# A change to a kernel

A Trainium2 kernel in raw Bass. Each change is traced through the code before it is run; then its result is given, and at the end why.

## The inputs

From the reference program:

~~~python
kernel_name = 'mk_seq_postln_d1_jaxref_r8_44db34'
~~~

The reference program's inputs, by name, type and shape:

~~~text
L0_attn_hidden_states: float32 [2, 1024, 512]
L0_attn_up_w: float32 [128, 512]
L0_attn_gate_w: float32 [128, 512]
L0_attn_local_point: float32 [128]
L0_attn_local_approx_output: float32 [512, 128]
L0_attn_fuse_weight: float32 [512, 128, 6]
L0_attn_discount_factor: float32 [6]
L0_attn_ffn_gate_w: float32 [1248, 512]
L0_attn_ffn_up_w: float32 [1248, 512]
L0_attn_ffn_down_w: float32 [512, 1248]
L0_ffn_c1_w: float32 [16, 512]
L0_ffn_c2_w: float32 [1792, 16]
L0_ffn_w1: float32 [1792, 512]
L0_ffn_w2t: float32 [1792, 512]
~~~

## The kernel

This version passes the check below. Parts that the changes do not touch are left out, as marked.

~~~python
from contextlib import ExitStack, contextmanager
import concourse.bass as bass
from concourse import mybir
F32 = mybir.dt.float32
F16 = mybir.dt.float16
BF16 = mybir.dt.bfloat16
I32 = mybir.dt.int32
U8 = mybir.dt.uint8
ALU = mybir.AluOpType
ACT = mybir.ActivationFunctionType
AX = mybir.AxisListType
P = 128
TOKENS, H, S, G = 2048, 512, 128, 6
F1, F2, RANK, SPARSITY = 1248, 1792, 16, 32
THD, EPS = 2.5, 1e-5
KC = H // P
GT = 512
GROUPS = TOKENS // GT
TPG = GT // P
C1 = -(-F1 // P)
C2 = F2 // P
U1, U2 = C1 // 2, C2 // 2
BLOCKS = F2 // SPARSITY
COPIES = P // RANK
PICK_COLS = 448
PICKS = F2 // PICK_COLS
PB = PICK_COLS // SPARSITY
BPC = P // SPARSITY
# ... lines 29 to 31 left out
AUX_AT = W2_AT + C2 * W2_SLOT
AUX_WORDS = 2048
W1_AT = AUX_AT + AUX_WORDS
BIG_WORDS = W1_AT + C1 * W1_SLOT
TERMS = G + 1
RING = 3
XT_AT = W2_AT
FUSE_AT = XT_AT + 2 * KC * GT
UG_AT = FUSE_AT + (TERMS + 1) * H
TERM_AT = UG_AT + KC * 2 * S
UNUSED_AT = TERM_AT + TERMS * GT
assert UNUSED_AT + TPG * H <= W1_AT - W1_SLOT
TOP = 13
X1_SCALE = 2.0 ** 9
HID_SCALE = 2.0 ** -17
CONST_COLS = 5 + SPARSITY + P
PEAK_PARTS = (2, 3, 5, 7, 9, 10, 11)
PEAK_X1, PEAK_W1, PEAK_W2 = 2, GROUPS + 1, GROUPS + 2
SPREAD_TILES = GROUPS * TPG + 1
class Steps:
    def __init__(self, engine, sem):
        self.engine, self.sem, self.base, self.n = engine, sem, 0, 0
    def did(self, instruction):
        instruction.then_inc(self.sem, 1)
        self.n += 1
    def settle(self):
        self.engine.wait_ge(self.sem, self.base + self.n)
    @contextmanager
    def loop(self, start, end, per):
        base, n = self.base, self.n
        with self.engine.Fori(start, end) as i:
            self.base, self.n = base + n + (i - start) * per, 0
            yield i
            assert self.n == per, (self.n, per)
        self.base, self.n = base, n + (end - start) * per
def program(nc, x, x_t, ug_t, point, discount, fuse_t, w1_all, c1_t, c2_rep, w2_all, consts, out):
    ctx = ExitStack()
    with ctx:
        def sb(name, shape, dt):
            return ctx.enter_context(nc.sbuf_tensor(name, shape, dt))
        def sem(name):
            return ctx.enter_context(nc.semaphore(name))
# ... lines 74 to 113 left out
        def words(at, n):
            return big32[:, at:at + n]
# ... lines 116 to 118 left out
        def fuse_part(m, part):
            at = 2 * (FUSE_AT + m * H) + part * H
            return big16[:, at:at + H]
        def term_part(m, part, a=0, n=GT):
            at = 2 * (TERM_AT + m * GT) + part * GT + a
            return big16[:, at:at + n]
# ... lines 125 to 128 left out
        def w1_part(s, k, part):
            at = 2 * W1_AT + k * 2 * H + part * H
            return lambda a, n: big16[:, bass.ds(s * (2 * W1_SLOT) + (at + a), n)]
        def w2_part(c, k, part):
            at = 2 * W2_AT + k * 2 * H + part * H
            return lambda a, n: big16[:, bass.ds(c * (2 * W2_SLOT) + (at + a), n)]
        def x_part16(g, part, kc, a=0, n=GT):
            return xs[:, bass.ds(g * (2 * KC * GT) + ((part * KC + kc) * GT + a), n)]
        act32 = [work32[:, j * GT:(j + 1) * GT] for j in range(2)]
        def act_part(pair, j, part, a=0, n=GT):
            return work[:, bass.ds((pair % 2) * (4 * GT) + (4 * GT + (2 * j + part) * GT + a), n)]
        def spare_x(g, a, n):
            return xs[:, g * 2 * KC * GT + a:g * 2 * KC * GT + a + n]
# ... lines 142 to 156 left out
        def spread(g, c):
            at = 2 * (W1_AT + 7 * W1_SLOT) + c * GT
            return big16[:, bass.ds((g % 2) * (-8 * W1_SLOT) + at, GT)]
        spread_rows = nc.dram_tensor("spread_rows", [BLOCKS, SPREAD_TILES * P], F16).ap()
        def bank(name):
            return ctx.enter_context(nc.psum_tensor(name, [P, 512], F32))
# ... lines 163 to 209 left out
        def added(phase, g, t):
            return TPG * (1 + GROUPS * phase) + TPG * g + (t + 1)
        act_passed, vector_passed, tensor_passed = sem("act_passed"), sem("vector_passed"), sem("tensor_passed")
        FUSE_LOADS = ((0, 2), (2, 4), (4, 6), (6, TERMS))
        def u_bank(g):
            return (pa, pick_a)[g % 2]
        def delta_bank(g):
            return (pb, pick_b)[g % 2]
        def apart(engine, passed):
            engine.sem_inc(passed, 1)
        block = ctx.enter_context(nc.Block())
        @block.sync
        def _(sp):
            def load_first(kc):
                sp.dma_start(ug[:, kc * 2 * S:(kc + 1) * 2 * S], ug_t[:, kc * 2 * S:(kc + 1) * 2 * S]).then_inc(ug_in[kc], 16)
                sp.dma_start(xt[0][:, kc * GT:(kc + 1) * GT], x_t[:, kc, 0:GT]).then_inc(xt_in[0][kc], 16)
            def load_xt(g, pieces=range(KC)):
                for kc in pieces:
                    sp.dma_start(xt[g % 2][:, kc * GT:(kc + 1) * GT], x_t[:, kc, g * GT:(g + 1) * GT]).then_inc(xt_in[g][kc], 16)
            def load_fuse(i):
                m0, m1 = FUSE_LOADS[i]
                sp.dma_start(words(FUSE_AT + (m0 + 1) * H, (m1 - m0) * H), fuse_t[:, m0 * H:m1 * H]).then_inc(fuse_in[i], 16)
# ... lines 232 to 245 left out
            def load_w1(i):
                sp.dma_start(w1_raw[:, i * half:(i + 1) * half], w1_all[:, i * half:(i + 1) * half]).then_inc(w1_in[i], 16)
# ... lines 248 to 262 left out
            def store_turned(i):
                sp.wait_ge(turned_copied, i + 1)
                sp.dma_start(spread_rows[:, i * P:(i + 1) * P], turned).then_inc(spread_out, 16)
            def turned_stored(i):
                sp.wait_ge(spread_out, 16 * (i + 1))
                sp.sem_inc(turned_free, 1)
            def turn_x1(i):
                g, t = i // TPG, i % TPG
                sp.wait_ge(x1_lo, i + 1)
                for part in range(2):
                    at = (g * 2 + part) * KC * GT
                    dst = xs[:, at:at + KC * GT].rearrange("p (k t) -> p k t", k=KC)[:, :, t * P:(t + 1) * P]
                    sp.dma_start(dst, x1_part[part], transpose=True).then_inc(x1_turned, 16)
            def x1_arrived(i):
                sp.wait_ge(x1_turned, 32 * (i + 1))
                sp.sem_inc(x1t_ready, 1)
            def send(i, nxt=True):
                store_turned(i)
                if nxt:
                    turn_x1(i + 1)
                turned_stored(i)
                if nxt:
                    x1_arrived(i + 1)
            def load_spread(g):
                at = 2 * (W1_AT + 7 * W1_SLOT) - (g % 2) * 8 * W1_SLOT
                dst = big16[:, at:at + C2 * GT].rearrange("p (c t) -> p c t", c=C2)
                src = spread_rows[:, (g * TPG + 1) * P:((g + 1) * TPG + 1) * P].rearrange("(c b) t -> b c t", b=BPC)
                for b in range(BPC):
                    sp.dma_start(dst[b * SPARSITY:(b + 1) * SPARSITY, :, :],
                                 src[b:b + 1, :, :].broadcast_to([SPARSITY, C2, GT])).then_inc(spread_in[g], 16)
            def store_rows(g):
                sp.wait_ge(rows_out, TPG * (g + 1))
                sp.dma_start(out[g * GT:(g + 1) * GT, :].rearrange("(t p) m -> p t m", p=P),
                             rows[:, g * TPG:(g + 1) * TPG, :]).then_inc(out_done, 16)
            LAST = GROUPS - 1
# ... lines 298 to 328 left out
        def _(pe):
            def split_product(dst, weights, g, between=None):
                apart(pe, tensor_passed)
                for kc in range(KC):
                    for wp, xp in ((0, 0), (0, 1), (1, 0)):
                        mm = nc.tensor.matmul(dst[:, :], weights(wp)(kc * P, P), x_part16(g, xp, kc),
                                              start=(kc == 0 and wp == xp), stop=(kc == KC - 1 and wp == 1))
                    if between is not None:
                        between(kc)
                return mm
            def second_product(pair, j, weights, first, last, done=None, free=None):
                for t in range(TPG):
                    if free is not None:
                        pe.wait_ge(banks_added, free(t))
                    if t == 0 or free is not None:
                        apart(pe, tensor_passed)
                    for ap, wp in ((0, 0), (0, 1), (1, 0)):
                        mm = nc.tensor.matmul(acc[t][:, :], act_part(pair, j, ap, t * P, P), weights(wp)(0, H),
                                              start=(first and ap == wp), stop=(last and ap == 1))
                    if done is not None:
                        mm.then_inc(done, 1)
            ug_v = ug.rearrange("p (k s) -> p k s", k=KC)
            def peaks(i, parts, dst):
                pe.wait_ge(max_part, PEAK_PARTS[i])
                if i == 0:
                    pe.wait_ge(const_in, 16)
                for c, part in enumerate(parts):
                    mm = nc.tensor.matmul(dst[:, c * P:(c + 1) * P], part.broadcast_to([P, P]), ident32, start=True, stop=True)
                mm.then_inc(peak_ready, 1)
            def group_peaks(g, m):
                if g == 0 and m == 5:
                    return
                elif g == 0 and m is None:
                    pe.wait_ge(terms_ready, G)
                    peaks(1, [t_part[:, 1:2]], delta_bank(0))
                elif g == 0 and m == G:
                    peaks(PEAK_X1, [x_part[:, 1:2], c1_part], u_bank(0))
                elif g and m == (0, 5, 4, 4)[g]:
                    pe.wait_ge(terms_ready, min(g + 1, GROUPS - 1) * G)
                    if g + 1 < GROUPS:
# ... lines 369 to 419 left out
            for g in range(GROUPS):
                if g == 0:
                    both_products(1, [(part, kc) for kc in range(KC) for part in range(2)])
                elif g + 1 < GROUPS:
                    up_and_delta(g + 1)
                taylor(g)
# ... lines 426 to 441 left out
            def turn_winner(i, dst):
                pe.wait_ge(winner_ready, i + 1)
                nc.tensor.transpose(dst[:, :].bitcast(F16)[:, H:H + P],
                                    winner[:, bass.ds(((i + 1) % 2) * P, P)], ident16[:, :]).then_inc(winner_turned, 1)
            def turn_z(tile, dst):
                pe.wait_ge(z_cut, tile + 1)
                nc.tensor.transpose(dst[:, :].bitcast(BF16)[:, 0:P], z_split, ident_bf[:, :])
                turn_winner(tile, dst)
            def scores(tile, k, dst):
                if k == 0:
                    pe.wait_ge(z_stacked, tile + 1)
                    pe.wait_ge(turned_copied, tile + 1)
                elif k == 1:
                    pe.wait_ge(score_used, tile * PICKS + 4)
                else:
                    pe.wait_ge(score_used, tile * PICKS + (PICKS + k - 1))
                nc.tensor.matmul(dst[:, 0:PICK_COLS], z_stack, c2_stack[:, k * PICK_COLS:(k + 1) * PICK_COLS],
                                 start=True, stop=True).then_inc(score_ready, 1)
            def unit1(g, u, tile=None, own=None, start=False, converted=False, after_gate=None):
                for j in range(2):
                    n = g * C1 + u * 2 + j
                    s = (C1 - 1 - j) - u * 2
                    if not (start and j == 0):
                        pe.wait_ge(silu_ready, n)
                    if converted:
                        pe.wait_ge(w1_lo, 3 * n + 1)
                    split_product(pa, lambda part: w1_part(s, 0, part), g,
                                  z_product(tile, *own, pick_a) if tile is not None and j == 0 else None).then_inc(gate_ready, 1)
                    if after_gate is not None and j == 0:
                        after_gate()
                    if tile is not None and j == 1:
                        scores(tile, 0, pick_a)
                        scores(tile, 1, pick_b)
                    if not (start and j == 0):
                        pe.wait_ge(swiglu_ready, n)
                    if converted:
                        pe.wait_ge(w1_lo, 3 * n + 2)
                    split_product(pb, lambda part: w1_part(s, 1, part), g).then_inc(up_ready, 1)
                    if tile is not None:
                        if j == 0:
                            turn_z(tile, pick_a)
                        else:
                            scores(tile, 2, pick_a)
            def down(g, u, kind, scored=None):
                before = g * U1 + u - 1
                for j in range(2):
                    m = before * 2 + j
                    slot = (C1 - 1 - j) - (u - 1) * 2 if kind != "last" else 1 - j
                    pe.wait_ge(act_lo, m + 1)
                    first, last = kind == "first" and j == 0, kind == "last" and j == 1
                    second_product(before, j, lambda part: w1_part(slot, 2, part), first, last,
                                   done=down_ready if last else None,
                                   free=(lambda t: added(1, g - 1, t)) if first else None)
                    if j == 0 and scored is not None:
                        scores(scored, 3, pick_b)
            def group1(g):
                def t(u):
                    return (g - 1) * TPG + (u - 1)
                unit1(g, 1)
                down(g, 1, "first")
                with pe.Fori(2, U1) as u:
                    unit1(g, u, t(u - 1), (g - 1, u - 2))
                    down(g, u, "middle", t(u - 1))
            pe.wait_ge(xlo_ready, 1)
            pe.wait_ge(u_copied, GROUPS)
            pe.wait_ge(delta_ready, GROUPS)
            for u in range(U1):
                unit1(0, u, start=(u == 0), converted=True,
                      after_gate=(lambda: peaks(PEAK_W2, [w_part[:, 2:3]], pick_b)) if u == U1 - 1 else None)
                if u == 1:
                    pe.wait_ge(sum_copied, GROUPS * TPG)
                if u:
                    pe.wait_ge(w1_lo, 3 * 2 * u)
                    down(0, u, "first" if u == 1 else "middle")
            pe.wait_ge(c1_lo, 1)
            pe.wait_ge(c2_stacked, 1)
            pe.wait_ge(xlo_ready, GROUPS)
            unit1(1, 0)
            down(1, 0, "last")
            with pe.Fori(1, GROUPS - 1) as g:
                group1(g)
                unit1(g + 1, 0, g * TPG - 1, (g - 1, TPG - 1))
                down(g + 1, 0, "last", scored=g * TPG - 1)
            group1(GROUPS - 1)
            def second2(g, u, kind, after_first):
                before = g * U2 + u - 1
                for j in range(2):
                    c = (u - 1) * 2 + j if kind != "last" else C2 - 2 + j
                    pe.wait_ge(act_lo, N1 + before * 2 + j + 1)
                    first, last = kind == "first" and j == 0, kind == "last" and j == 1
                    second_product(before + GROUPS * U1, j, lambda part: w2_part(c, 1, part), first, last,
                                   done=sparse_ready if last else None,
                                   free=(lambda t: added(2, g - 1, t)) if first else None)
                    if j == 0:
                        after_first()
            def hidden(dst, c, g, between):
                apart(pe, tensor_passed)
                split_product(dst, lambda part: w2_part(c, 0, part), g, between).then_inc(hid_ready, 1)
            def unit2(g, u, after_first, after_hidden, after_third, kind, start=False, between=None):
                for j, dst in enumerate((pa, pb)):
                    n = g * C2 + u * 2 + j
                    if not start:
                        pe.wait_ge(masked, n - 1)
                    hidden(dst, u * 2 + j, g, between if j == 0 else None)
                    (after_first, after_hidden)[j]()
                if kind == "phase 1":
                    before = GROUPS * U1 - 1
                    for j in range(2):
                        pe.wait_ge(act_lo, before * 2 + j + 1)
                        second_product(before, j, lambda part: w1_part(1 - j, 2, part), False, j == 1,
                                       done=down_ready if j else None)
                        if j == 0:
                            after_third()
                    return
                if kind != "none":
                    second2(g, u, kind, after_third)
            pe.wait_ge(w2_lo, 2 * C2 + 4)
            pe.wait_ge(silu_ready, N1)
            pe.wait_ge(swiglu_ready, N1)
            def none():
                pass
            def s(tile, *picks):
                def go():
                    for k in picks:
                        scores(tile, k, pick_bank[k % 2])
                return go
            def zt(tile):
                return lambda: turn_z(tile, pick_a)
            def z2(tile, g, t):
                return z_product(tile, g, t, pick_a)
            tile = (GROUPS - 1) * TPG - 1
            unit2(0, 0, none, zt(tile), s(tile, 0, 1), "phase 1", start=True, between=z2(tile, GROUPS - 2, TPG - 1))
            s(tile, 2)()
            with pe.Fori(0, 2) as g:
                for i in range(2):
                    tile = g * 2 + ((GROUPS - 1) * TPG + i)
                    if i == 0:
                        unit2(g, 1, s(tile - 1, 3), none, none, "first")
                    unit2(g, 2 * i + 2, s(tile - 1, 3) if i else none, none, none, "middle")
                    unit2(g, 2 * i + 3, none, zt(tile), s(tile, 0, 1), "middle", between=z2(tile, GROUPS - 1, g * 2 + i))
                    s(tile, 2)()
                unit2(g, 6, none, none, none, "middle")
                unit2(g + 1, 0, none, none, none, "last")
            for g in (2, 3):
                unit2(g, 1, s(GROUPS * TPG - 1, 3) if g == 2 else none, none, none, "first")
                if g == 2:
                    turn_winner(GROUPS * TPG, pick_b)
                with pe.Fori(2, U2 if g == 2 else U2 - 1) as u:
                    unit2(g, u, none, none, none, "middle")
                if g == 2:
                    unit2(3, 0, none, none, none, "last")
            def second_tile(unit, t, done=False):
                for j in range(2):
                    if t == 0:
                        pe.wait_ge(act_lo, N1 + unit * 2 + j + 1)
                    for ap, wp in ((0, 0), (0, 1), (1, 0)):
                        mm = nc.tensor.matmul(acc[t][:, :], act_part(unit + GROUPS * U1, j, ap, t * P, P),
                                              w2_part((unit % U2) * 2 + j, 1, wp)(0, H), start=False,
                                              stop=(done and j == 1 and ap == 1))
                if done:
                    mm.then_inc(sparse_ready, 1)
            LAST_UNIT = GROUPS * U2 - 1
            unit2(3, U2 - 1, none, none, none, "none")
            for unit, t in ((1, 0), (1, 1), (1, 2), (0, 0), (0, 1), (1, 3), (0, 2), (0, 3)):
                second_tile(LAST_UNIT - unit, t, unit == 0)
        @block.scalar
        def _(act):
            act.wait_ge(vectors_in, 16 * 2)
            act.activation(factor, disc_sb[:, :], ACT.Exp, scale=-1.0).then_inc(factor_ready, 1)
            def fuse_high(m):
                if m:
                    act.wait_ge(fuse_lo, m)
                act.activation(fuse_part(m, 0), fuse_raw[m], ACT.Copy, scale=fuse_scale[:, m:m + 1]).then_inc(fuse_hi, 1)
            def x_hi(g, i):
                act.wait_ge(x_scaled, g + 1)
                act.activation(xs[:, bass.ds(g * (2 * KC * GT), KC * GT)], xt[i], ACT.Copy,
                               scale=x_scale[:, bass.ds(g, 1)]).then_inc(xhi_ready, 1)
            def make_delta(g):
                act.wait_ge(delta_pre_ready, g + 1)
                if g == 0:
                    act.wait_ge(point_negated, 1)
                else:
                    act.wait_ge(terms_ready, g * G)
                act.activation(delta_size, delta_bank(g)[:, :], ACT.Abs, bias=point_sb[:, 0:1]).then_inc(delta_sized, 1)
                act.activation(delta_bank(g)[:, :], delta_bank(g)[:, :], ACT.Identity, bias=point_sb[:, 0:1]).then_inc(delta_ready, 1)
            def copy_sums(g, tiles=range(TPG)):
                for t in tiles:
                    act.wait_ge(taylor_ready, g * TPG + t + 1)
                    act.activation(rows[:, g * TPG + t, :], acc[t][:, :], ACT.Copy, scale=t_inv[:, g:g + 1]).then_inc(sum_copied, 1)
            def terms_high(g):
                act.wait_ge(u_ready, g + 1)
                act.wait_ge(term_scaled, g + 1)
                if g:
                    act.wait_ge(term_lo, g * TERMS + 1 - RING)
                act.activation(term[g * TERMS % RING], u_bank(g)[:, :], ACT.Copy, scale=t_in[:, g:g + 1]).then_inc(u_copied, 1)
                for m in range(TERMS):
                    n = g * TERMS + m
                    if m:
                        act.wait_ge(terms_ready, g * G + m)
                    else:
                        act.wait_ge(u_copied, g + 1)
                    if g and m < G:
                        act.wait_ge(term_used, (g - 1) * G + m + 1)
                    elif g:
                        act.wait_ge(taylor_ready, g * TPG)
                    act.activation(term_part(m, 0), term[n % RING], ACT.Copy).then_inc(term_hi, 1)
                    if g == 0 and m < G:
                        fuse_high(m + 1)
                    if g == 0 and m == 2:
                        x_hi(0, 0)
                    if g == 1 and m == 1:
                        x_hi(1, 1)
                    if g == 2 and m == 5:
                        act.wait_ge(c2_rest, 1)
                        act.activation(c2_round, c2_raw, ACT.Copy).then_inc(c2_cast, 1)
                    if g == 3 and m == 2:
                        copy_sums(2)
                    if g == 3 and m == 4:
                        act.wait_ge(c2_stacked, 1)
                        x_hi(2, 0)
                    if g == 3 and m == 5:
                        x_hi(3, 1)
            def w1_high(d0, d1):
                for d in range(d0, d1):
                    s = C1 - 1 - d
                    for k in range(3):
                        if d:
                            act.wait_ge(w1_lo, 3 * (d - 1) + k + 1)
                        act.activation(w1_part(s, k, 0)(0, H), w1_raw[:, s * W1_SLOT + k * H:s * W1_SLOT + (k + 1) * H],
                                       ACT.Copy, scale=w_scale[:, 0:1]).then_inc(w1_hi, 1)
            make_delta(0)
            act.wait_ge(fuse_scaled, 1)
            fuse_high(0)
            terms_high(0)
            make_delta(1)
            copy_sums(0)
            terms_high(1)
            make_delta(2)
            act.wait_ge(c1_scaled, 1)
            act.activation(c1_hi_part, c1_raw, ACT.Copy, scale=c1_scale).then_inc(c1_hi, 1)
            act.wait_ge(c2_in, 16)
            act.activation(c2_round, c2_raw, ACT.Copy).then_inc(c2_cast, 1)
            copy_sums(1)
            terms_high(2)
            make_delta(3)
# ... lines 687 to 691 left out
            def swiglu(g, u, start=False, tile=None, slots=None):
                pair = g * U1 + u
                for j in range(2):
                    n = g * C1 + u * 2 + j
# ... lines 696 to 709 left out
            def x1_high(tile):
                act.wait_ge(x1_ready, tile + 1)
                act.wait_ge(x1t_ready, tile + 1)
                apart(act, act_passed)
                act.activation(x1_part[0], rows[:, bass.ds(tile, 1), :].rearrange("p a m -> p (a m)"), ACT.Copy,
                               scale=X1_SCALE).then_inc(x1_hi, 1)
            def w2_high(c0, c1):
                act.wait_ge(w_scaled, 2)
                with act.Fori(c0, c1) as c:
                    for k in range(2):
                        act.wait_ge(w2_lo, c * 2 + (k + 1))
                        apart(act, act_passed)
                        act.activation(w2_part(c, k, 0)(0, H), big32[:, bass.ds(c * W2_SLOT + (W2_AT + W2_SHIFT + k * H), H)],
                                       ACT.Copy, scale=w_scale[:, 1:2]).then_inc(w2_hi, 1)
            def prepare(u):
                def go(at, j):
                    if at == 0:
                        if (u, j) in W1_BEFORE_UP:
                            w1_high(*W1_BEFORE_UP[u, j])
                    elif (u, j) in W1_AFTER_UP:
                        w1_high(*W1_AFTER_UP[u, j])
                    elif u == 0:
                        copy_sums(GROUPS - 1, range(2 * j, 2 * j + 2))
                    if u == U1 - 1:
                        prepare_w2(2 * j + at)
                return go
            def prepare_w2(i):
                w2_high(W2_PLAN[i], W2_PLAN[i + 1])
            for u in range(U1):
                swiglu(0, u, start=(u == 0), slots=prepare(u))
            swiglu(1, 0, slots=lambda at, j: prepare_w2(4 + 2 * j + at))
            act.wait_ge(w2_lo, 2 * C2 + 4)
            with act.Fori(1, GROUPS - 1) as g:
                with act.Fori(1, U1) as u:
                    swiglu(g, u, tile=g * TPG + u - (TPG + 1))
                swiglu(g + 1, 0)
            with act.Fori(1, U1) as u:
                swiglu(GROUPS - 1, u, tile=u + (GROUPS - 1) * TPG - (TPG + 1))
            def hidden(g, u, high=None):
                for j in range(2):
                    n = g * C2 + u * 2 + j
                    act.wait_ge(masked, n + 1)
                    act.wait_ge(act_lo, N1 + n - 1)
                    apart(act, act_passed)
                    act.activation(act_part(GROUPS * U1 + g * U2 + u, j, 0), act32[j], ACT.Relu, scale=HID_SCALE)
                    act.activation(act32[j], act32[j], ACT.Relu, scale=HID_SCALE).then_inc(act_hi, 1)
                if high is not None:
                    x1_high(high + (GROUPS - 1) * TPG)
            with act.Fori(0, 2) as g:
                hidden(g, 0)
                hidden(g, 1, high=g * 2)
# ... lines 761 to 764 left out
                hidden(g, 6)
            with act.Fori(2, GROUPS) as g:
                with act.Fori(0, U2) as u:
                    hidden(g, u)
        @block.gpsimd
        def _(pool):
            def low(pair, j, n):
                pool.wait_ge(act_hi, n + 1)
                nc.gpsimd.tensor_tensor(act_part(pair, j, 1), act32[j], act_part(pair, j, 0), ALU.subtract).then_inc(act_lo, 1)
            def terms_low(g):
                for m in range(0 if g else 1, TERMS):
                    n = g * TERMS + m
                    pool.wait_ge(term_hi, n + 1)
                    nc.gpsimd.tensor_tensor(term_part(m, 1), term[n % RING], term_part(m, 0), ALU.subtract).then_inc(term_lo, 1)
            def add_rows(g):
                pool.wait_ge(sum_copied, (g + 1) * TPG)
                pool.dma_start(rows[:, g * TPG:(g + 1) * TPG, :],
                               x[g * GT:(g + 1) * GT, :].rearrange("(t p) m -> p t m", p=P),
                               accum_op=ALU.add).then_inc(rows_in[g], 16)
# ... lines 784 to 789 left out
            add_rows(GROUPS - 1)
            with pool.Fori(1, GROUPS * (U1 + U2)) as u:
                for j in range(2):
                    low(u, j, u * 2 + j)
        @block.vector
        def _(dve):
# ... lines 796 to 801 left out
            def power_scales(m, e, s, inv, signal):
                m, e, s, inv = (a.bitcast(I32) for a in (m, e, s, inv))
                step(v.tensor_scalar(e, m, 0x7F800000, None, ALU.bitwise_and))
                settle()
                step(v.tensor_scalar(e, e, float((127 - 40) << 23), float((127 + 40) << 23), ALU.max, ALU.min))
                settle()
                step(v.tensor_scalar(inv, e, float(-(TOP << 23)), None, ALU.add))
                v.tensor_scalar(s, e, -1.0, float((254 + TOP) << 23), ALU.mult, ALU.add).then_inc(signal, 1)
            def take_tile(tile, t, scalar):
                r = rows[:, bass.ds(tile, 1), :].rearrange("p a m -> p (a m)")
                v.scalar_tensor_tensor(out=r, in0=acc[t][:, :], scalar=scalar, in1=r,
                                       op0=ALU.mult, op1=ALU.add).then_inc(banks_added, 1)
            def peaks(i, n, src):
                dve.wait_ge(peak_ready, i + 1)
                step(v.tensor_reduce(peak[:, 0:n], src[:, 0:n * P].rearrange("p (n k) -> p n k", n=n), axis=AX.X, op=ALU.max))
                settle()
            def small_constants():
                dve.wait_ge(const_in, 16)
                step(v.tensor_copy(ident16[:, :], ident32))
                step(v.tensor_copy(ident_bf[:, :], ident32))
                step(v.tensor_copy(rev_wide[:, :].rearrange("p (b j) -> p b j", j=SPARSITY), rev32.unsqueeze(1).broadcast_to([P, PB, SPARSITY])))
            def rest_c2():
                dve.wait_ge(c2_cast, 1)
                v.scalar_tensor_tensor(out=c2_raw, in0=c2_round, scalar=c2_later, in1=c2_raw,
                                       op0=ALU.mult, op1=ALU.add).then_inc(c2_rest, 1)
            def stack_c2():
                dve.wait_ge(c2_cast, 2)
                v.scalar_tensor_tensor(out=c2_stack[:, :], in0=c2_round, scalar=c2_last, in1=c2_raw,
                                       op0=ALU.mult, op1=ALU.add).then_inc(c2_stacked, 1)
            def w1_max(i):
                dve.wait_ge(w1_in[i // 3], 16)
                at = (i // 3 * 5 + i % 3 * 2) * W1_SLOT
                n = (1 if i % 3 == 2 else 2) * W1_SLOT
                step(v.tensor_reduce(w1_part_max[:, i:i + 1], w1_raw[:, at:at + n], axis=AX.X, op=ALU.max,
                                     apply_absolute_value=True))
            def w1_low(d0, d1):
                for d in range(d0, d1):
                    s = C1 - 1 - d
                    for k in range(3):
                        dve.wait_ge(w1_hi, 3 * d + k + 1)
                        v.scalar_tensor_tensor(out=w1_part(s, k, 1)(0, H), in0=w1_raw[:, s * W1_SLOT + k * H:s * W1_SLOT + (k + 1) * H],
                                               scalar=w_scale[:, 0:1], in1=w1_part(s, k, 0)(0, H),
                                               op0=ALU.mult, op1=ALU.subtract).then_inc(w1_lo, 1)
            def scale_phase1():
                peaks(PEAK_W1, 1, pb)
                power_scales(peak[:, 0:1], w_exp[:, 0:1], w_scale[:, 0:1], w_inv[:, 0:1], w_scaled)
# ... lines 848 to 859 left out
            def fuse_max(i):
                m0, m1 = FUSE_LOADS[i]
                dve.wait_ge(fuse_in[i], 16)
                step(v.tensor_reduce(f_part[:, i:i + 1], words(FUSE_AT + (m0 + 1) * H, (m1 - m0) * H), axis=AX.X, op=ALU.max,
                                     apply_absolute_value=True))
            def size_factor():
                dve.wait_ge(factor_ready, 1)
                step(v.tensor_reduce(factor_max, factor, axis=AX.X, op=ALU.max))
            def scale_fuse():
                settle()
                step(v.tensor_reduce(f_max, f_part, axis=AX.X, op=ALU.max))
                settle()
                step(v.scalar_tensor_tensor(out=f_max, in0=factor_max, scalar=1.0, in1=f_max, op0=ALU.max, op1=ALU.mult))
                settle()
                power_scales(f_max, f_exp, f_scale, f_inv, f_scaled)
            def spread_fuse_scale():
                dve.wait_ge(f_scaled, 1)
                step(v.tensor_copy(fuse_scale[:, 0:1], f_scale))
                v.tensor_scalar(fuse_scale[:, 1:TERMS], factor, f_scale, None, ALU.mult).then_inc(fuse_scaled, 1)
            def x_piece(g, kc):
                dve.wait_ge(xt_in[g][kc], 16)
                step(v.tensor_reduce(x_quarter[:, kc:kc + 1], xt[g % 2][:, kc * GT:(kc + 1) * GT], axis=AX.X, op=ALU.max,
                                     apply_absolute_value=True))
            def x_whole(g):
                settle()
                v.tensor_reduce(x_part[:, g:g + 1], x_quarter, axis=AX.X, op=ALU.max).then_inc(max_part, 1)
            def x_max(g):
                for kc in range(KC):
                    dve.wait_ge(xt_in[g][kc], 16)
                v.tensor_reduce(x_part[:, g:g + 1], xt[g % 2], axis=AX.X, op=ALU.max,
                                apply_absolute_value=True).then_inc(max_part, 1)
            def size_u(g):
                dve.wait_ge(u_ready, g + 1)
                step(v.tensor_reduce(u_max, u_bank(g)[:, :], axis=AX.X, op=ALU.max, apply_absolute_value=True))
            def size_delta(g):
                dve.wait_ge(delta_sized, g + 1)
                step(v.tensor_reduce(d_max, delta_size, axis=AX.X, op=ALU.max))
            def bound_terms(g):
                settle()
                step(v.tensor_scalar(k_two, d_max, THD, 1.0, ALU.min, ALU.max))
                step(v.tensor_tensor(d_two, d_max, d_max, ALU.mult))
                settle()
                step(v.tensor_tensor(k_two, k_two, k_two, ALU.mult))
                step(v.tensor_tensor(d_two, d_two, d_two, ALU.mult))
                settle()
                step(v.scalar_tensor_tensor(out=d_two, in0=d_two, scalar=1.0, in1=k_two, op0=ALU.max, op1=ALU.mult))
            def bound_sums(g):
                settle()
                v.scalar_tensor_tensor(out=t_part[:, g:g + 1], in0=d_two, scalar=f_inv, in1=u_max, op0=ALU.mult,
                                       op1=ALU.mult).then_inc(max_part, 1)
            def keep_delta(g):
                dve.wait_ge(delta_sized, g + 1)
                step(v.scalar_tensor_tensor(out=u_bank(g)[:, :], in0=delta_size, scalar=THD, in1=delta_bank(g)[:, :],
                                            op0=ALU.is_le, op1=ALU.mult))
            def scale_terms(g):
                if g == 1:
                    peaks(1, 1, delta_bank(0))
                else:
                    peaks(g + 1 if g else 0, 2, delta_bank(g - 1) if g else acc[TPG - 1])
                power_scales(peak[:, 0:1] if g == 1 else peak[:, 1:2], t_exp[:, g:g + 1], t_scale[:, g:g + 1], t_inv[:, g:g + 1], t_scaled)
                dve.wait_ge(t_scaled, g + 1)
                v.tensor_tensor(t_in[:, g:g + 1], t_scale[:, g:g + 1], f_inv, ALU.mult).then_inc(term_scaled, 1)
            def first_term_low():
                dve.wait_ge(term_hi, 1)
                v.tensor_tensor(term_part(0, 1), term[0], term_part(0, 0), ALU.subtract).then_inc(term_lo, 1)
            def make_terms(g):
                for m in range(1, TERMS):
                    n = g * TERMS + m
                    if m == 1:
                        dve.wait_ge(u_copied, g + 1)
                        dve.wait_ge(delta_ready, g + 1)
                    else:
                        dve.wait_ge(terms_ready, g * G + m - 1)
                    if n >= RING:
                        dve.wait_ge(term_lo, n + 1 - RING)
                    if n == 1:
                        first_term_low()
                    if m == 5:
                        keep_delta(g)
                        settle()
                    v.tensor_tensor(term[n % RING], term[(n - 1) % RING], (u_bank if m >= 5 else delta_bank)(g)[:, :],
                                    ALU.mult).then_inc(terms_ready, 1)
                    if g == 0:
                        if m == 4:
                            x_piece(1, 1)
                            x_piece(1, 2)
                            x_low(0)
                        fuse_low(m)
                    else:
                        between_terms(g, m)
            def fuse_low(m):
                dve.wait_ge(fuse_hi, m + 1)
                v.scalar_tensor_tensor(out=fuse_part(m, 1), in0=fuse_raw[m], scalar=fuse_scale[:, m:m + 1], in1=fuse_part(m, 0),
                                       op0=ALU.mult, op1=ALU.subtract).then_inc(fuse_lo, 1)
            def between_terms(g, m):
                if g == 1:
                    if m == 2:
                        x_low(1)
                    elif m == 4:
                        w1_max(0)
                    elif m == 6:
                        low_c1()
                elif g == 2 and m == 2:
                    rest_c2()
                elif g == 2 and m == 4:
                    w1_max(2)
                elif g == 3 and m == 2:
                    stack_c2()
                elif g == 3 and m in (3, 4, 5):
                    w1_max(m)
            def x_low(g):
                dve.wait_ge(xhi_ready, g + 1)
                lo = xs[:, ((g * 2 + 1) * KC) * GT:((g * 2 + 2) * KC) * GT]
                hi = xs[:, (g * 2 * KC) * GT:((g * 2 + 1) * KC) * GT]
                v.scalar_tensor_tensor(out=lo, in0=xt[g % 2], scalar=x_scale[:, g:g + 1], in1=hi,
                                       op0=ALU.mult, op1=ALU.subtract).then_inc(xlo_ready, 1)
            def scale_c1():
                power_scales(peak[:, 1:2], c1_exp, c1_scale, c1_inv, c1_scaled)
            def low_c1():
                dve.wait_ge(c1_hi, 1)
                v.scalar_tensor_tensor(out=c1_lo_part, in0=c1_raw, scalar=c1_scale, in1=c1_hi_part, op0=ALU.mult, op1=ALU.subtract).then_inc(c1_lo, 1)
            x_piece(0, 0)
            x_piece(0, 1)
            fuse_max(0)
            x_piece(0, 2)
            x_piece(0, 3)
            dve.wait_ge(vectors_in, 16 * 2)
            v.tensor_scalar(point_sb[:, 0:1], point_sb[:, 0:1], -1.0, None, ALU.mult).then_inc(point_negated, 1)
            size_factor()
            fuse_max(1)
            x_whole(0)
            size_delta(0)
            bound_terms(0)
            fuse_max(2)
            size_u(0)
            fuse_max(3)
            scale_fuse()
            bound_sums(0)
            spread_fuse_scale()
            x_piece(1, 0)
            scale_terms(0)
            power_scales(peak[:, 0:1], x_exp[:, 0:1], x_scale[:, 0:1], x_inv[:, 0:1], x_scaled)
            fuse_low(0)
            make_terms(0)
            size_u(1)
            size_delta(1)
            bound_terms(1)
            bound_sums(1)
            x_piece(1, 3)
            x_whole(1)
            dve.wait_ge(small_in, 16)
            v.tensor_reduce(c1_part, c1_raw.rearrange("p k r -> p (k r)"), axis=AX.X, op=ALU.max, apply_absolute_value=True).then_inc(max_part, 1)
            scale_terms(1)
            peaks(PEAK_X1, 2, u_bank(0))
            power_scales(peak[:, 0:1], x_exp[:, 1:2], x_scale[:, 1:2], x_inv[:, 1:2], x_scaled)
            scale_c1()
            small_constants()
            make_terms(1)
            for g in (2, 3):
                x_max(g)
                size_u(g)
                size_delta(g)
                bound_terms(g)
                bound_sums(g)
                if g == 2:
                    w1_max(1)
                scale_terms(g)
                power_scales(peak[:, 0:1], x_exp[:, g:g + 1], x_scale[:, g:g + 1], x_inv[:, g:g + 1], x_scaled)
                make_terms(g)
            settle()
            v.tensor_reduce(w_part[:, 0:1], w1_part_max, axis=AX.X, op=ALU.max).then_inc(max_part, 1)
            scale_phase1()
            w1_low(0, 1)
            scale_phase1_sums()
            w1_low(1, W1_BEFORE)
            def swiglu(g, u, j):
                n = g * C1 + u * 2 + j
                dve.wait_ge(up_ready, n + 1)
                dve.wait_ge(silu_ready, n + 1)
                v.scalar_tensor_tensor(out=act32[j], in0=pb[:, :], scalar=up_out[:, bass.ds(g, 1)], in1=act32[j],
                                       op0=ALU.mult, op1=ALU.mult).then_inc(swiglu_ready, 1)
            def row(g, t):
                return rows[:, bass.ds(g * TPG + t, 1), :].rearrange("p a m -> p (a m)")
            def take(g, ready, scalar, tiles=range(TPG)):
                for t in tiles:
                    dve.wait_ge(ready, g * TPG + (t + 1))
                    take_tile(g * TPG + t, t, scalar)
            def moments(g, phase, tiles=range(TPG)):
                for t in tiles:
                    dve.wait_ge(banks_added, added(phase, g, t))
                    apart(dve, vector_passed)
                    step(v.bn_stats(stats[:, t, :], row(g, t)))
                if not tiles:
                    return
                settle()
                apart(dve, vector_passed)
                for t in tiles:
                    step(v.bn_aggr(mv[:, t, :], stats[:, t, :]))
# ... lines 1058 to 1067 left out
                def size(factor):
                    step(v.scalar_tensor_tensor(out=ya_, in0=y_, scalar=factor, in1=y_, op0=ALU.mult, op1=ALU.mult))
                    settle()
                    step(v.tensor_tensor(ya_, ya_, ve_, ALU.mult))
                    settle()
                def refine(term):
                    step(v.scalar_tensor_tensor(out=y_, in0=ya_, scalar=term, in1=y_, op0=ALU.add, op1=ALU.mult))
                    settle()
# ... lines 1076 to 1086 left out
            CUBE = 3.0 / 8.0
            NORM_STEPS = 2 * TPG + 3 + 7
            def x1_low(tile):
                dve.wait_ge(x1_hi, tile + 1)
                v.scalar_tensor_tensor(out=x1_part[1], in0=rows[:, bass.ds(tile, 1), :].rearrange("p a m -> p (a m)"),
                                       scalar=X1_SCALE, in1=x1_part[0], op0=ALU.mult, op1=ALU.subtract).then_inc(x1_lo, 1)
            def cut_z(tile, src):
                dve.wait_ge(z_ready, tile + 1)
                def pieces(a, n):
                    return z_split[:, a * RANK:(a + n) * RANK].rearrange("p (n r) -> p n r", r=RANK)
                def wide(z, n):
                    return z.unsqueeze(1).broadcast_to([P, n, RANK])
# ... lines 1099 to 1107 left out
            def copy_turned(i, src):
                dve.wait_ge(winner_turned, i + 1)
                dve.wait_ge(turned_free, i + 1)
                v.tensor_copy(turned, src[:, :].bitcast(F16)[0:BLOCKS, H:H + P]).then_inc(turned_copied, 1)
            def stack_z(tile, src):
                dve.wait_ge(winner_turned, tile + 1)
                v.tensor_copy(z_stack, src[:, :].bitcast(BF16)[:, 0:P]).then_inc(z_stacked, 1)
                copy_turned(tile, src)
            Z_STEPS, PICK_STEPS = 4, 3
# ... lines 1117 to 1134 left out
            def w2_low(c0, c1):
                dve.wait_ge(w_scaled, 2)
                with dve.Fori(c0, c1) as c:
                    for k in range(2):
                        dve.wait_ge(w2_hi, c * 2 + (k + 1))
                        v.scalar_tensor_tensor(out=w2_part(c, k, 1)(0, H), in0=big32[:, bass.ds(c * W2_SLOT + (W2_AT + W2_SHIFT + k * H), H)],
                                               scalar=w_scale[:, 1:2], in1=w2_part(c, k, 0)(0, H),
                                               op0=ALU.mult, op1=ALU.subtract).then_inc(w2_lo, 1)
            def w2_max(i):
                dve.wait_ge(w2_in[i], 16)
                c0, c1 = W2_PIECES[i]
                step(v.tensor_reduce(w2_part_max[:, i:i + 1], w2_raw[:, c0 * W2_SLOT:c1 * W2_SLOT], axis=AX.X,
                                     op=ALU.max, apply_absolute_value=True))
            def w2_peak():
                settle()
                v.tensor_reduce(w_part[:, 2:3], w2_part_max, axis=AX.X, op=ALU.max).then_inc(max_part, 1)
            def scale_phase2():
                peaks(PEAK_W2, 1, pick_b)
                power_scales(peak[:, 0:1], w_exp[:, 1:2], w_scale[:, 1:2], w_inv[:, 1:2], w_scaled)
                settle()
                dve.wait_ge(w_scaled, 2)
                step(v.scalar_tensor_tensor(out=hid_out, in0=w_inv[:, 1:2], scalar=2.0 ** 8, in1=w_inv[:, 1:2],
                                            op0=ALU.mult, op1=ALU.mult))
            for u in range(U1):
                for j in range(2):
                    if u == U1 - 1:
                        if j == 0:
                            scale_phase2()
# ... lines 1163 to 1168 left out
                    if (u, j) == (0, 0):
                        x_low(2)
                    elif (u, j) == (1, 0):
                        x_low(3)
                    elif (u, j) == (2, 0):
                        w2_max(0)
                    elif (u, j) == (2, 1):
                        w2_max(1)
                    elif (u, j) == (3, 0):
                        w2_max(2)
                    elif (u, j) == (3, 1):
                        w2_max(3)
                        w2_max(4)
                        w2_peak()
                    if u == U1 - 1:
                        w2_low(W2_PLAN[2 * j + 1], W2_PLAN[2 * j + 2])
            for j in range(2):
# ... lines 1186 to 1191 left out
            def unit1(g, u, tile, nxt=None):
                cut_z(tile, pick_a)
                swiglu(g, u, 0)
                stack_z(tile, pick_a)
                if nxt is not None:
                    x1_low(nxt)
                pick(tile, 0, pick_a)
                pick(tile, 1, pick_b)
                pick(tile, 2, pick_a)
                swiglu(g, u, 1)
                if nxt is not None:
                    pick(tile, 3, pick_b)
            TILE_STEPS = Z_STEPS + PICKS * PICK_STEPS - 1
            def first_unit1(g, last=None, ahead=range(TPG), behind=()):
                moments(g - 1, 1, ahead)
                swiglu(g, 1, 0)
                moments(g - 1, 1, behind)
                normalise(g - 1, x1_ready, low=g * TPG - TPG)
                swiglu(g, 1, 1)
                if last is not None:
                    pick(last, 3, pick_b)
            def tile_units1(g):
                with steps.loop(2, U1, TILE_STEPS) as u:
                    unit1(g, u, (g - 1) * TPG + (u - 2), (g - 1) * TPG + (u - 1))
            dve.wait_ge(w2_lo, 2 * C2 + 4)
# ... lines 1217 to 1219 left out
            first_unit1(1, ahead=(), behind=range(TPG))
            with steps.loop(1, GROUPS - 1, NORM_STEPS + TPG * TILE_STEPS) as g:
                tile_units1(g)
                unit1(g + 1, 0, g * TPG - 1)
# ... lines 1224 to 1226 left out
            def mask_hidden(g, u):
                if isinstance(u, int) and u == 0:
                    dve.wait_ge(spread_in[g], 16 * BPC)
                for j in range(2):
                    n = g * C2 + u * 2 + j
                    dve.wait_ge(hid_ready, n + 1)
                    dve.wait_ge(act_lo, N1 + n - 1)
                    apart(dve, vector_passed)
                    v.scalar_tensor_tensor(out=act32[j], in0=spread(g, u * 2 + j), scalar=own_rank, in1=(pa, pb)[j][:, :],
                                           op0=ALU.is_equal, op1=ALU.mult).then_inc(masked, 1)
# ... lines 1237 to 1245 left out
            def first_unit(g, tile, phase, signal, low=None):
                settle()
                mask_hidden(g, 1)
                if tile is not None:
                    pick(tile, 3, pick_b)
                moments((g - 1) % GROUPS, phase)
                normalise((g - 1) % GROUPS, signal, low=low)
# ... lines 1253 to 1270 left out
            for g in (2, 3):
                first_unit(g, GROUPS * TPG - 1 if g == 2 else None, 2, rows_out)
                if g == 2:
                    copy_turned(GROUPS * TPG, pick_b)
                with dve.Fori(2, U2) as u:
                    mask_hidden(g, u)
                if g == 2:
# ... lines 1278 to 1283 left out
INPUTS = ["x", "x_t", "ug_t", "point", "discount", "fuse_t", "w1_all", "c1_t", "c2_rep", "w2_all", "consts"]
def constants():
    import numpy as np
    c = np.zeros((P, CONST_COLS), np.float32)
    for p in range(P):
        piece = p // RANK
        for at, cut in ((0, piece // 3), (2, piece % 3)):
            c[p, at] = -1.0 if cut >= 1 else 0.0
            c[p, at + 1] = -1.0 if cut == 2 else 0.0
    c[:, 4] = SPARSITY - np.arange(P) % SPARSITY
    c[:, 5:5 + SPARSITY] = np.arange(SPARSITY, 0, -1)
    c[:, 5 + SPARSITY:] = np.eye(P)
    return c
def kernel(L0_attn_hidden_states, L0_attn_up_w, L0_attn_gate_w, L0_attn_local_point, L0_attn_local_approx_output,
           L0_attn_fuse_weight, L0_attn_discount_factor, L0_attn_ffn_gate_w, L0_attn_ffn_up_w, L0_attn_ffn_down_w,
           L0_ffn_c1_w, L0_ffn_c2_w, L0_ffn_w1, L0_ffn_w2t):
    import numpy as np
    import concourse.bacc as bacc
    from concourse import mybir as _mybir
    from concourse.bass_utils import run_bass_kernel_spmd
    a = np.asarray
    X = a(L0_attn_hidden_states).reshape(TOKENS, H)
    def chunks_first(w):
        return w.reshape(-1, P, KC, P).transpose(3, 0, 2, 1)
    def padded(w, axis):
        pad = [(0, 0), (0, 0)]
        pad[axis] = (0, C1 * P - F1)
        return np.pad(w, pad)
# ... lines 1312 to 1317 left out
    arrays = {
# ... lines 1319 to 1322 left out
        "discount": np.tile(a(L0_attn_discount_factor).reshape(1, G), (P, 1)),
# ... lines 1324 to 1326 left out
        "c2_rep": np.tile(a(L0_ffn_c2_w).T, (COPIES, 1)),
# ... lines 1328 to 1332 left out
    args = [nc.dram_tensor(f"in_{k}", arrays[k].shape, F32, kind="ExternalInput").ap() for k in INPUTS]
    args.append(nc.dram_tensor("out_0", (TOKENS, H), F32, kind="ExternalOutput").ap())
# ... lines 1335 to 1338 left out
~~~

## The check

Each version is built for the chip and then run in the instruction-level simulator with its race detector on. The run must end, and the outputs must be finite and agree with the reference within bounds. A version can fail by a data race, a semaphore race, a deadlock, NaN or inf, wrong values, a read of memory that it has not written, or a refusal by the build. The simulator fills memory that was never written with NaN and refuses most reads of bytes that still belong to an earlier tile.

## Change 1, to the kernel above

~~~diff
--- before.py
+++ after.py
@@ -499,7 +499,7 @@
                     return (g - 1) * TPG + (u - 1)
                 unit1(g, 1)
                 down(g, 1, "first")
-                with pe.Fori(2, U1) as u:
+                for u in range(2, U1):
                     unit1(g, u, t(u - 1), (g - 1, u - 2))
                     down(g, u, "middle", t(u - 1))
             pe.wait_ge(xlo_ready, 1)
@@ -518,7 +518,7 @@
             pe.wait_ge(xlo_ready, GROUPS)
             unit1(1, 0)
             down(1, 0, "last")
-            with pe.Fori(1, GROUPS - 1) as g:
+            for g in range(1, GROUPS - 1):
                 group1(g)
                 unit1(g + 1, 0, g * TPG - 1, (g - 1, TPG - 1))
                 down(g + 1, 0, "last", scored=g * TPG - 1)
@@ -572,7 +572,7 @@
             tile = (GROUPS - 1) * TPG - 1
             unit2(0, 0, none, zt(tile), s(tile, 0, 1), "phase 1", start=True, between=z2(tile, GROUPS - 2, TPG - 1))
             s(tile, 2)()
-            with pe.Fori(0, 2) as g:
+            for g in range(2):
                 for i in range(2):
                     tile = g * 2 + ((GROUPS - 1) * TPG + i)
                     if i == 0:
@@ -586,7 +586,7 @@
                 unit2(g, 1, s(GROUPS * TPG - 1, 3) if g == 2 else none, none, none, "first")
                 if g == 2:
                     turn_winner(GROUPS * TPG, pick_b)
-                with pe.Fori(2, U2 if g == 2 else U2 - 1) as u:
+                for u in range(2, U2 if g == 2 else U2 - 1):
                     unit2(g, u, none, none, none, "middle")
                 if g == 2:
                     unit2(3, 0, none, none, none, "last")
@@ -647,7 +647,7 @@
                     act.activation(term_part(m, 0), term[n % RING], ACT.Copy).then_inc(term_hi, 1)
                     if g == 0 and m < G:
                         fuse_high(m + 1)
-                    if g == 0 and m == 2:
+                    if g == 0 and m == 3:
                         x_hi(0, 0)
                     if g == 1 and m == 1:
                         x_hi(1, 1)
@@ -940,9 +940,7 @@
                     v.tensor_tensor(term[n % RING], term[(n - 1) % RING], (u_bank if m >= 5 else delta_bank)(g)[:, :],
                                     ALU.mult).then_inc(terms_ready, 1)
                     if g == 0:
-                        if m == 4:
-                            x_piece(1, 1)
-                            x_piece(1, 2)
+                        if m == 5:
                             x_low(0)
                         fuse_low(m)
                     else:
@@ -955,9 +953,8 @@
                 if g == 1:
                     if m == 2:
                         x_low(1)
-                    elif m == 4:
+                    elif m == 6:
                         w1_max(0)
-                    elif m == 6:
                         low_c1()
                 elif g == 2 and m == 2:
                     rest_c2()
@@ -1001,10 +998,12 @@
             power_scales(peak[:, 0:1], x_exp[:, 0:1], x_scale[:, 0:1], x_inv[:, 0:1], x_scaled)
             fuse_low(0)
             make_terms(0)
+            x_piece(1, 1)
             size_u(1)
             size_delta(1)
             bound_terms(1)
             bound_sums(1)
+            x_piece(1, 2)
             x_piece(1, 3)
             x_whole(1)
             dve.wait_ge(small_in, 16)
~~~

### Trace

1. Hunks in order.
 - `group1`: the PE loop over `u` in 2..4 becomes a Python loop.
 - The PE loop over `g` in 1..2 around `group1` becomes a Python loop.
 - The phase 2 PE loop over `g` in 0..1 becomes a Python loop.
 - The PE loop over `u` (2..6 for g=2, 2..5 for g=3) becomes a Python loop.
 - ScalarE: `x_hi(0, 0)` moves from m=2 to m=3 of `terms_high(0)` (xs group 0 high, `xt[0]`, `xhi_ready`).
 - VectorE: `x_low(0)` moves from m=4 to m=5 of `make_terms(0)` (`xlo_ready`), and `x_piece(1,1)` and `x_piece(1,2)` leave m=4.
 - `between_terms(1, ...)`: `w1_max(0)` moves from m=4 to m=6, ahead of `low_c1()`.
 - `x_piece(1,1)` now stands before `size_u(1)`, and `x_piece(1,2)` after `bound_sums(1)` (`x_quarter`, `xt_in[1][kc]`).

2. Do the unrolled `group1` trips form the same instructions? C1 = 10, U1 = 5, TPG = 4.
 - For g=1, u=2: `t(u - 1)` = 0 and `own` = (0, 0).
 - In `unit1`, n = 14, s = 5 for j=0, and n = 15, s = 4 for j=1. Waits are `silu_ready` 14 and 15.
 - `down(1, 2, "middle", 0)`: before = 6, m = 12 and 13, slots 7 and 6, waits `act_lo` 13 and 14.
 - For u=4: s = 1 and 0, tile 2, `down` m = 16 and 17, slots 3 and 2.
 These are the values a register loop gives. `bass.ds(s * ..., n)` with an integer is already used by `unit1(0, u, ...)`.

3. Outer PE loop, g=1 then g=2.
 - After `group1(1)`: `unit1(2, 0, 3, (0, 3))` and `down(2, 0, "last", scored=3)`. before = 9, m = 18 and 19, slots 1 and 0.
 - g=2: `unit1(3, 0, 7, (1, 3))`, before = 14, m = 28 and 29. Then `group1(3)`.
 Could a late-bound closure see the wrong `g`? `group1(g)` has its own parameter, and the `lambda t: added(1, g - 1, t)` and weight lambdas belong to `down`/`unit1` calls and are called inside them. The binding is sound. The body of `z_product` is left out; it receives the same tuple values as integers.

4. Phase 2 PE loop, g=0 and 1.
 - g=0: tiles 12 and 13. g=1: tiles 14 and 15.
 - With i=0, `s(tile - 1, 3)` is tile 11 for g=0 and tile 13 for g=1. The call before the loop used tile 11, so the chain joins.
 - `turn_winner` takes column `((i+1)%2)*P`, for tile 12 column 128.
 - `zt(tile)` and `s(tile, ...)` bind their arguments as parameters, so reassigning `tile` does no harm.
 - `unit2(g + 1, 0, ..., "last")`: `before` = 6 for g=0 and 13 for g=1, c = 12 and 13.
 The following loops: g=2 runs u=2..6; g=3 runs u=2..5, then `unit2(3, 6, ..., "none")` follows. No trip is lost, and n reaches 55. The last `act_lo` target, N1 + 56, is about a hundred, the same value the other engines produce.

5. Does removing the loop instructions lose ordering on the PE? The printed loops carry no wait of their own; each `pe.wait_ge` and each `apart` is inside the called functions and stays. By the Trainium skill's TensorE page, matmuls start and complete in program order, so the PSUM writes keep their order. That page also warns of LDWEIGHTS moving ahead of matmuls in flight; the data waits in front of each product, `act_lo`, `silu_ready`, `w1_lo`, are unchanged. No cross-engine edge came from a branch.

6. Deadlock around `x_hi(0, 0)` and `x_low(0)`?
 - ScalarE at m=3 waits `terms_ready` 3, writes `term_part(3, 0)`, runs `fuse_high(4)` with `fuse_lo` 4, then `x_hi` with `x_scaled` 1.
 - VectorE issues `power_scales(..., x_scaled)` before `make_terms(0)`. `fuse_low(0)` to `fuse_low(3)` give `fuse_lo` 4 by the end of m=3.
 - VectorE at m=4 runs term 4, then `fuse_low(4)`, which waits `fuse_hi` 5. `fuse_high(4)` supplies it before `x_hi`.
 - VectorE at m=5 waits `terms_ready` 4 and `term_lo` 3, runs `keep_delta`, the multiply, then `x_low(0)` with `xhi_ready` 1. ScalarE reaches `x_hi` without needing anything from VectorE m=5.
 - Then `fuse_low(5)` waits `fuse_hi` 6: ScalarE m=4 has `terms_ready` 4 and `fuse_lo` 5, both given.
 Had `x_low` stayed at m=4 it would still work; at m=5 there is no cycle.

7. Who else touches `xt[0]` and xs group 0? `x_low(0)` still waits for `xhi_ready`, so it reads a finished high part. `x_hi(1, 1)` comes later in `terms_high(1)`, keeping the counts 1, 2 in order, and `xlo_ready` 1 still means group 0. The reload of `xt[0]` for group 2 is in left-out lines of `sync`, so its gate is unseen. `x_hi(2, 0)` comes in group 3. `delta_size` is read in `keep_delta` at m=5 before `x_low(0)`; its address is left out, and the write only moved later than that read.

8. `x_piece` moves. `x_quarter` column 0 is written by `x_piece(1, 0)` before `scale_terms(0)`, column 1 after `make_terms(0)`, columns 2 and 3 after `bound_sums(1)`. `x_whole(1)` starts with `settle()`, which waits on every counted step, all four columns included. Each piece keeps `xt_in[1][kc]` 16, so no read precedes its load. The earlier read of `x_quarter` by `x_whole(0)` lies many settles back. The `max_part` order stays x_part 0, t_part 0, t_part 1, x_part 1, c1, matching `PEAK_PARTS` 2, 3, 5.

9. Does PE need a piece before `size_u(1)`? `peaks(1, ...)` needs `max_part` 3, which is `bound_sums(1)`. That comes after `x_piece(1, 1)` only, which depends on a DMA. `both_products(1, ...)` is left out; on printed lines nothing waits for a `step` of VectorE but VectorE itself.

10. `w1_max(0)` at g=1, m=6. It waits `w1_in[0]` 16 and writes `w1_part_max` column 0. `terms_ready` 12 is already issued by the m=6 multiply, so ScalarE can pass `make_delta(2)`. Then `low_c1()` waits `c1_hi` 1; `c1_scaled` came from `scale_c1()` earlier. The load had to finish without VectorE m=5 before, and still may. The final read of `w1_part_max` is after `settle()`, and `w1_low`, which rewrites w1 bytes, comes much later. Closed by that settle.

11. Step accounting: `Steps.n` outside `steps.loop` grows by the same total, since three reductions only moved. The loop asserts on `per` cover unchanged code.

12. Weighing. No printed edge disappears, counts keep their order, and unrolled indices equal the loop values. The riskiest access is the later `x_low(0)` read of `xt[0]`, ordered after `x_hi` by `dve.wait_ge(xhi_ready, g + 1)`; its only unseen partner is the reload gate in `sync`. The forecast is a pass.

Verdict before the run: it passes the check (chance of passing: 88 in 100).

### Result

The version passed the check. It also gave the right result on a Trainium2 chip.

## Why change 1 passed

A near version deadlocked:

~~~text
DeadlockException: Deadlock detected!
simulate(): machine quiescent with 32 timeline(s) still parked — deadlock:
  core 0 I-4580: parked on SemWait { wait: SyncWait { sync_type: semaphore, id: 184, ant_name: Some("terms_ready"), wait_mode: sem_ge_imm, wait_value: Some(11), wait_reg: None }, receive_overhead_ns: 4 }
  core 0 I-506: parked on SemWait { wait: SyncWait { sync_type: semaphore, id: 180, ant_name: Some("term_lo"), wait_mode: sem_ge_imm, wait_value: Some(13), wait_reg: None }, receive_overhead_ns: 29 }
[cut]
~~~

From that version to this one:

~~~diff
--- before.py
+++ after.py
@@ -954,8 +954,7 @@
                     if m == 2:
                         x_low(1)
-                    elif m == 4:
-                        low_c1()
                     elif m == 6:
                         w1_max(0)
+                        low_c1()
                 elif g == 2 and m == 2:
                     rest_c2()
~~~

The place most easily broken is `between_terms`, where VectorE stops in `low_c1()` on `dve.wait_ge(c1_hi, 1)`. ScalarE raises `c1_hi` only after `terms_high(1)` and `make_delta(2)`, in program order. `terms_high(1)` waits `terms_ready` at `g * G + m`, up to 12, and `make_delta(2)` waits for 12 as well. VectorE's multiply for m=6 raises the count to 12 before `between_terms(1, 6)` runs. So `low_c1()` under `elif m == 6` waits for nothing that VectorE has still to issue. `c1_scaled` was given earlier by `scale_c1()`.

The near version called `low_c1()` at m=4. VectorE then parks with `terms_ready` at 6 + 4 = 10. ScalarE at m=5 needs 11, the value in the first message line. `c1_hi` lies behind that wait, so the two block each other. The second line, `term_lo` 13, is term n = 12 (g=1, m=5), which Pool cannot cut without ScalarE's `term_hi`; the waiter is likely the PE in `taylor`, whose body is left out. The messages do not print the `c1_hi` wait; that VectorE is parked there follows from the code. The rule comes from the code: a wait on an in-order queue must not need a signal that depends on later work of the same queue.

The trace in hindsight. Step 10 decided it: `terms_ready` 12 is issued by the m=6 multiply before `low_c1()`, so ScalarE can get to `c1_hi`. The near run's park at 11 fits the same chain. Step 12 names the `x_low(0)` read of `xt[0]` as the riskiest access, while the tight edge shown by the near run is the one closed in step 10. Steps 3, 7 and 9 rested partly on left-out lines (`z_product`, the reload gate of `xt[0]`, the address of `delta_size`, `both_products`). The simulator pass settles those doubts for the simulator; the separate chip run gave the right result. Step 6's remark that `x_low` at m=4 "would still work" agrees with the waits but is not run.

To carry over. When a call that waits for another engine moves within an interleaved term loop, count which signals the other engine needs before it reaches its increment, and check that this queue issues all of them before the wait.
